# A change to a kernel

A Trainium2 kernel in raw Bass. Each change is traced through the code before it is run; then its result is given, and at the end why.

## The inputs

From the reference program:

~~~python
kernel_name = 'mk_prb_d1_jaxref_r4_11364c'
_drawn_inputs = setup_inputs
def setup_inputs(seed: int=0):
    np.random.seed(seed)
    _w = jnp.asarray
    def _L0_attn_setup():
        import jax, jax.numpy as jnp
        import numpy as np
        DIM = 256
        HEADS = 16
        HEAD_DIM = DIM // HEADS
        B, S = (4, 1024)
        key = jax.random.key(seed)
        ks = jax.random.split(key, 8)
        sc = 1.0 / np.sqrt(DIM)
        return {'x': jax.random.normal(ks[0], (B, S, DIM), dtype=jnp.float32), 'Wq': jax.random.normal(ks[1], (DIM, DIM), dtype=jnp.float32) * sc, 'Wk': jax.random.normal(ks[2], (DIM, DIM), dtype=jnp.float32) * sc, 'Wv': jax.random.normal(ks[3], (DIM, DIM), dtype=jnp.float32) * sc, 'Wp': jax.random.normal(ks[4], (DIM, DIM), dtype=jnp.float32) * sc, 'bp': jnp.zeros((DIM,), dtype=jnp.float32), 'conv_w': jax.random.normal(ks[5], (DIM, 3), dtype=jnp.float32) * (1.0 / np.sqrt(3.0)), 'conv_b': jnp.zeros((DIM,), dtype=jnp.float32)}
    _L0_attn_in = _L0_attn_setup()
    def _L0_ffn_setup():
        import jax, jax.numpy as jnp
        import numpy as np
        DIM = 256
        HIDDEN = 768
        SCALE = 1.0 / 127.0
        def _dequant(w_int, dtype):
            return w_int.astype(dtype) * jnp.asarray(SCALE, dtype)
        key = jax.random.key(seed)
        k_x, k_g, k_u, k_d = jax.random.split(key, 4)
        x = jax.random.normal(k_x, (4, 512, DIM), dtype=jnp.float32)
        w_gate = jax.random.randint(k_g, (HIDDEN, DIM), -127, 128, dtype=jnp.int32)
        w_up = jax.random.randint(k_u, (HIDDEN, DIM), -127, 128, dtype=jnp.int32)
        w_down = jax.random.randint(k_d, (DIM, HIDDEN), -127, 128, dtype=jnp.int32)
        return {'x': x, 'w_gate': w_gate, 'w_up': w_up, 'w_down': w_down}
    _L0_ffn_in = _L0_ffn_setup()
    _d = {'L0_attn_x': _L0_attn_in['x'], 'L0_attn_Wq': _L0_attn_in['Wq'], 'L0_attn_Wk': _L0_attn_in['Wk'], 'L0_attn_Wv': _L0_attn_in['Wv'], 'L0_attn_Wp': _L0_attn_in['Wp'], 'L0_attn_bp': _L0_attn_in['bp'], 'L0_attn_conv_w': _L0_attn_in['conv_w'], 'L0_attn_conv_b': _L0_attn_in['conv_b'], 'L0_ffn_w_gate': _L0_ffn_in['w_gate'], 'L0_ffn_w_up': _L0_ffn_in['w_up'], 'L0_ffn_w_down': _L0_ffn_in['w_down']}
    _x0 = _d['L0_attn_x']
    _d['L0_attn_x'] = jax.random.normal(jax.random.fold_in(jax.random.key(seed), 1), (8, 1024, 256), dtype=_x0.dtype)
    del _x0
    return _d
def setup_inputs(seed=0):
    import zlib
    import numpy as np
    out = dict(_drawn_inputs(seed))
    spreads = {'L0_attn_bp': (0.0, 2.0), 'L0_attn_conv_b': (0.0, 2.0)}
    factors = {'L0_attn_Wq': 64.0,
     'L0_attn_Wk': 64.0,
     'L0_attn_Wv': 64.0,
     'L0_attn_Wp': 8.0,
     'L0_attn_conv_w': 8.0}
    for name, (base, spread) in spreads.items():
        noise = np.random.default_rng([zlib.crc32(name.encode()), seed]).standard_normal(out[name].shape)
        drawn = base * np.exp(spread * noise) if base else spread * noise
        out[name] = jnp.asarray(drawn.astype(out[name].dtype))
    for name, factor in factors.items():
        out[name] = (out[name] * factor).astype(out[name].dtype)
    return out
~~~

## The kernel

This version passes the check below. Parts that the changes do not touch are left out, as marked.

~~~python
from contextlib import ExitStack
import concourse.bass as bass
from concourse import mybir
ALU = mybir.AluOpType
ACT = mybir.ActivationFunctionType
AX = mybir.AxisListType
F32 = mybir.dt.float32
F16 = mybir.dt.float16
I32 = mybir.dt.int32
P = 128
CHUNK = 512
TILES = CHUNK // P
PAIR = 2 * P
BANK = 512
HEADS = 16
EPS = 1e-5
FFN_SCALE = 1.0 / 127.0
EXPONENT = 0x7F800000
EXACT_INT = 2048.0
X_UP = 2.0 ** 10
W_UP = 2.0 ** 14
H_DOWN = 2.0 ** -20
TINY = 2.0 ** -96
WARM_UP = 14
D_BY_ACT = 4
X_SPLIT = 4
FIRST_X_SPLIT = 3
Y_SPLIT = (2, 3)
Y_PROJECT = 4
def build(nc, x, wqT, wkT, wvT, wpT, bp, conv_w, conv_b, wgT, wuT, wdT, out):
    NB, S, D = x.shape
    HID = wgT.shape[1]
    KT = D // P
    J = HID // P
    HPB = HEADS // KT
    HD = D // HEADS
    CB = S // CHUNK
    GROUP = 32
    G = P // GROUP
    AW = P + HPB
    VW = GROUP + 1
    assert CB == 2 and KT == 2 and TILES == 4 and KT * D == BANK and KT * PAIR == BANK
    x_v = x.rearrange("b (c i p) d -> (b c) p i d", c=CB, p=P)
    out_v = out.rearrange("b (c i p) d -> (b c) p i d", c=CB, p=P)
    def at(b, c, per_step, k):
        return b * (CB * per_step) + (c * per_step + k)
    with ExitStack() as ctx:
        def sb(name, shape, dt=F32):
            return ctx.enter_context(nc.sbuf_tensor(name, shape, dt))
        def sem(name):
            return ctx.enter_context(nc.semaphore(name))
# ... lines 52 to 65 left out
        ident = sb("ident", [P, P])
        head_mask = sb("head_mask", [P, P])
        half = sb("half", [P, TILES])
        GROUPS = [["k", "v", "q"], ["g", "u"], ["d", "cw", "cb", "p"]]
        COL = {n: i for i, n in enumerate(sum(GROUPS, []))}
# ... lines 71 to 80 left out
        def col(of, name):
            return of[:, COL[name]:COL[name] + 1]
# ... lines 83 to 108 left out
        q_sb = sb("q_sb", [P, CB, KT, CHUNK])
        first_acc = sb("first_acc", [P, KT, VW])
        whole_acc = sb("whole_acc", [P, KT, VW])
        state = sb("state", [P, KT, AW])
        den = sb("den", [P, 2, 2, KT, HPB])
        rden = sb("rden", [P, 2, 2, KT, HPB])
        attn = sb("attn", [P, TILES, D])
        first_q_relu = attn[:, :, :].rearrange("p (k i) d -> p k (i d)", k=KT)
        local = sb("local", [P, KT, S])
        y = sb("y", [P, KT, CHUNK])
        yh = sb("yh", [P, KT, CHUNK], F16)
# ... lines 120 to 126 left out
        ps = ctx.enter_context(nc.psum_tensor("ps", [P, 8, BANK], F32))
        def gate_bank(j):
            return 2 * ((j + 1) % 2)
        STATE = 6
        QKV = [4, 6]
        TURNED = [5, 7]
        MAX_BANK = [7, STATE, 7]
        SPREAD_COL = 2 * P
        FIRST_TURNED = [6, 5]
        FIRST_Q = 4
        WP = [4, 5]
        DOWN = [gate_bank(J - 2), 7]
        LAST_QKV = [[4, 6], [2, 0]]
        LAST_YT = [[4, 5], [2, 3]]
        LAST_WP = [[7, 4], [0, 1]]
        LAST_DOWN = [6, 5]
        def halves(bank):
            return ps[:, bank, :].rearrange("p (k n) -> p k n", k=2)
        w_in = {n: sem(f"w{n}_loaded") for n in ["q", "k", "v", "p", "g", "u", "d"]}
        small_in = sem("small_loaded")
        consts = sem("consts_made")
        ones_made = sem("ones_made")
# ... lines 149 to 176 left out
        acc_done, state_ready = sem("acc_done"), sem("state_ready")
        acc_kept = sem("acc_kept")
        q_done, q_parts, q_ready = sem("q_done"), sem("q_parts"), sem("q_ready")
        k_flipped, q_flipped, q_read = sem("k_flipped"), sem("q_flipped"), sem("q_read")
        qkv_done, den_kept, den_inv, attn_ready = sem("qkv_done"), sem("den_kept"), sem("den_inv"), sem("attn_ready")
        yT_done, y_ready, yh_ready, yl_ready = sem("yT_done"), sem("y_ready"), sem("yh_ready"), sem("yl_ready")
        wp_done, out_ready = sem("wp_done"), sem("out_ready")
        gu_done, silu_ready, hid_ready = sem("gu_done"), sem("silu_ready"), sem("hid_ready")
        hh_ready, hl_ready, down_done, res_ready = sem("hh_ready"), sem("hl_ready"), sem("down_done"), sem("res_ready")
# ... lines 186 to 199 left out
        def _(sp):
# ... lines 201 to 216 left out
            load_weights("u", wuT, ffn_rows("u", wuT))
            sp.dma_start(x_in[:, 1, :, :], x_v[1]).then_inc(x_loaded[1], 16)
            load_weights("d", wdT, ffn_rows("d", wdT))
            load_weights("p", wpT, w_raw["p"][:, :, :])
            sp.dma_start(cw_raw[:, :, :], conv_w.rearrange("(k p) t -> p k t", p=P)).then_inc(small_in, 16)
            sp.dma_start(cb_raw[:, :], conv_b.rearrange("(k p) -> p k", p=P),
                         allow_slow_non_contiguous=True).then_inc(small_in, 16)
            sp.dma_start(bp_sb[:, :], bp.rearrange("(o n) -> o n", o=1).broadcast_to([P, D])).then_inc(bias_in, 16)
            def fill_bias(c):
                sp.dma_start(xb[:, c, :, :],
                             bp_sb[:, :].unsqueeze(1).broadcast_to([P, TILES, D])).then_inc(xb_filled[c], 16)
            sp.wait_ge(bias_in, 16)
            for c in range(CB):
                fill_bias(c)
            def store(b, c):
                sp.wait_ge(out_ready, at(b, c, 2, 2))
                sp.dma_start(out_v[b * CB + c], out_sb[:, c, :, :]).then_inc(out_stored[c], 16)
            def store_pair(b, c, p):
                tiles = slice(2 * p, 2 * p + 2)
                sp.wait_ge(out_ready, at(b, c, 2, p + 1))
                sp.dma_start(out_v[b * CB + c][:, tiles, :], out_sb[:, c, tiles, :]).then_inc(out_stored[c], 16)
            def step(b, c, attend, ahead):
                if not (isinstance(b, int) and b == NB - 1):
                    sp.wait_ge(xn_ready, at(b, c, 2, 2))
                    if isinstance(b, int) and b == 0 and c == 0:
                        sp.wait_ge(first_normed, 1)
                    sp.dma_start(x_in[:, c, :, :], x_v[CB * b + (c + CB)]).then_inc(x_loaded[c], 16)
                if ahead:
                    turn_x(*((b, 1) if c == 0 else (b + 1, 0)))
                if attend:
                    store(b - 1, c)
                if not (isinstance(b, int) and b == NB - 1):
                    sp.wait_ge(res_ready, at(b, c, 2, 2))
                    fill_bias(c)
            run(sp, step)
            for c, p in ((0, 0), (0, 1), (1, 0)):
                store_pair(NB - 1, c, p)
            sp.wait_ge(out_ready, NB * CB * 2)
            sp.dma_start(out_v[NB * CB - 1][:, 2, :], out_sb[:, 1, 2, :]).then_inc(out_stored[1], 16)
            for c in range(CB):
                sp.wait_ge(out_stored[c], 16 * NB + 16 + 16 * c)
        @block.gpsimd
        def _(pool):
# ... lines 260 to 263 left out
            def normalise(c, i):
                return nc.gpsimd.tensor_scalar(xn[:, i, :], x_in[:, c, i, :], neg_mean[:, c, i:i + 1],
                                               rstd[:, c, i:i + 1], ALU.add, ALU.mult)
# ... lines 267 to 294 left out
            nc.gpsimd.memset(ones[:, :], 1.0).then_inc(consts, 1)
            nc.gpsimd.memset(ident[:, :], 0.0).then_inc(consts, 1)
            nc.gpsimd.memset(head_mask[:, :], 1.0).then_inc(consts, 1)
            nc.gpsimd.memset(v_sb[:, :, :, GROUP:VW], 1.0).then_inc(ones_made, 1)
            nc.gpsimd.memset(xT[:, 0, :, 0:1], 0.0).then_inc(ones_made, 1)
            nc.gpsimd.memset(xT[:, 1, :, CHUNK + 1:CHUNK + 2], 0.0).then_inc(ones_made, 1)
            pool.wait_ge(consts, 4)
            nc.gpsimd.affine_select(out=ident[:, :], in_=ident[:, :], compare_op=ALU.not_equal, fill=1.0,
                                    base=0, pattern=[[-1, P]], channel_multiplier=1).then_inc(consts, 1)
            hm = head_mask[:, :].rearrange("p (h e) -> p h e", h=HPB)
            nc.gpsimd.affine_select(out=hm, in_=hm, compare_op=ALU.is_ge, fill=0.0, base=0,
                                    pattern=[[-HD, HPB], [0, HD]], channel_multiplier=1).then_inc(consts, 1)
            pool.wait_ge(consts, 6)
            nc.gpsimd.affine_select(out=hm, in_=hm, compare_op=ALU.is_ge, fill=0.0, base=HD - 1,
                                    pattern=[[HD, HPB], [0, HD]], channel_multiplier=-1).then_inc(consts, 1)
            pool.wait_ge(ln_ready, 1)
            nc.gpsimd.tensor_tensor(rstd[:, 0, 0:2], var_eps[:, 0, 0:2], half[:, 0:2], ALU.pow).then_inc(first_rstd, 1)
# ... lines 312 to 391 left out
        def _(act):
# ... lines 393 to 427 left out
            def y_high(b, c, p):
                cols = slice(p * PAIR, (p + 1) * PAIR)
                act.wait_ge(y_ready, at(b, c, 2, p + 1))
                nc.scalar.activation(yh[:, :, cols], y[:, :, cols], ACT.Copy).then_inc(yh_ready, 1)
            def step(b, c, attend, ahead):
# ... lines 433 to 489 left out
                for j in range(J):
# ... lines 491 to 508 left out
                        hidden_high(3)
                    else:
                        hidden_high(j - 1)
                    if attend and j == (Y_SPLIT[0] if ahead else 0):
                        y_high(b - 1, c, 0)
                    if attend and j == (Y_SPLIT[1] if ahead else 1):
                        y_high(b - 1, c, 1)
                    if past and ahead and j == (X_SPLIT if attend else FIRST_X_SPLIT):
                        x_high(*((b, 1) if c == 0 else (b + 1, 0)))
# ... lines 518 to 538 left out
        def _(dve):
# ... lines 540 to 666 left out
            def attention_scales():
# ... lines 668 to 674 left out
                scale_op(nc.vector.tensor_scalar(y_up, part_c, W_UP / 2, None, ALU.mult))
                nc.vector.tensor_tensor(cb[:, :], cb_raw[:, :], y_up.broadcast_to([P, KT]), ALU.mult).then_inc(taps_made, 1)
                nc.vector.scalar_tensor_tensor(out=cw[:, :, :], in0=cw_raw[:, :, :], scalar=1.0 / X_UP,
                                               in1=y_up.unsqueeze(2).broadcast_to([P, KT, 3]), op0=ALU.mult,
                                               op1=ALU.mult).then_inc(taps_made, 1)
                nc.vector.scalar_tensor_tensor(out=attn_to_y, in0=col(power, "v"), scalar=1.0 / (X_UP * W_UP),
                                               in1=y_up, op0=ALU.mult, op1=ALU.mult)
            def queried(banks, p):
                return ps[:, banks[p]:banks[p] + 2, 0:KT * AW].rearrange("p i (k n) -> p i k n", n=AW)
            def normalise(b, c, p, banks):
                dve.wait_ge(qkv_done, at(b, c, 2, p + 1))
                if not (isinstance(b, int) and b == 0 and c == 0):
                    dve.wait_ge(attn_ready, at(b, c, 2, p - 1))
                nc.vector.tensor_scalar(den[:, p, :, :, :], queried(banks, p)[:, :, :, P:AW], 1e-6, None,
                                        ALU.max).then_inc(den_kept, 1)
                dve.wait_ge(den_kept, at(b, c, 2, p + 1))
                nc.vector.reciprocal(rden[:, p, :, :, :], den[:, p, :, :, :]).then_inc(den_inv, 1)
                if not (isinstance(b, int) and b == 0 and c == 0):
                    dve.wait_ge(yT_done, at(b, c, 2, p - 1))
                dve.wait_ge(den_inv, at(b, c, 2, p + 1))
                nc.vector.tensor_tensor(
                    attn[:, 2 * p:2 * p + 2, :].rearrange("p i (k h e) -> p i k h e", k=KT, h=HPB),
                    queried(banks, p)[:, :, :, 0:P].rearrange("p i k (h e) -> p i k h e", h=HPB),
                    rden[:, p, :, :, :].unsqueeze(4).broadcast_to([P, 2, KT, HPB, HD]),
                    ALU.mult).then_inc(attn_ready, 1)
            def put_y(b, c, p, banks):
                cols = slice(p * PAIR, (p + 1) * PAIR)
                dve.wait_ge(yT_done, at(b, c, 2, p + 1))
                if p == 0:
                    dve.wait_ge(conv_done, at(b, c, KT, KT))
                if not (isinstance(b, int) and b == 0 and c == 0):
                    dve.wait_ge(yl_ready, at(b, c, 2, p - 1))
                    dve.wait_ge(wp_done, at(b, c, 2, p - 1))
                nc.vector.scalar_tensor_tensor(out=y[:, :, cols], in0=halves(banks[p]), scalar=attn_to_y,
                                               in1=local[:, :, c * CHUNK + p * PAIR:c * CHUNK + (p + 1) * PAIR],
                                               op0=ALU.mult, op1=ALU.add).then_inc(y_ready, 1)
            def y_low(b, c, p):
                cols = slice(p * PAIR, (p + 1) * PAIR)
                dve.wait_ge(yh_ready, at(b, c, 2, p + 1))
                nc.vector.tensor_tensor(yl[:, :, cols], y[:, :, cols], yh[:, :, cols],
                                        ALU.subtract).then_inc(yl_ready, 1)
            def output(b, c, p, banks):
                dve.wait_ge(wp_done, at(b, c, 2, p + 1))
                dve.wait_ge(res_ready, at(b, c, 2, p + 1))
                if not (isinstance(b, int) and b == 0):
                    dve.wait_ge(out_stored[c], b * 16)
                nc.vector.scalar_tensor_tensor(out=out_sb[:, c, 2 * p:2 * p + 2, :], in0=halves(banks[p]),
                                               scalar=y_down, in1=res[:, c, 2 * p:2 * p + 2, :],
                                               op0=ALU.mult, op1=ALU.add).then_inc(out_ready, 1)
# ... lines 724 to 731 left out
            def tap(b, c, k, side):
                done, before = (left_tap, mid_tap) if side == 0 else (conv_done, left_tap)
                dve.wait_ge(before, at(b, c, KT, k + 1))
                here = local[:, k, c * CHUNK:(c + 1) * CHUNK]
                nc.vector.scalar_tensor_tensor(out=here, in0=xT[:, c, k, side:side + CHUNK],
                                               scalar=cw[:, k, side:side + 1], in1=here,
                                               op0=ALU.mult, op1=ALU.add).then_inc(done, 1)
            def step(b, c, attend, ahead):
# ... lines 740 to 756 left out
                def put_first_q():
                    dve.wait_ge(q_parts, 1)
                    dve.wait_ge(q_read, 1)
                    nc.vector.tensor_tensor(q_sb[:, 0, :, :], q_sb[:, 0, :, :], first_q_relu,
                                            ALU.add).then_inc(q_ready, 1)
                def put_q(b, c):
                    dve.wait_ge(q_parts, at(b, c, 1, 1))
                    dve.wait_ge(q_read, at(b, c, 1, 1))
                    nc.vector.tensor_tensor(q_sb[:, c, :, :], q_exp[:, :, :], q_relu[:, :, :],
                                            ALU.add).then_inc(q_ready, 1)
                def put_state():
                    dve.wait_ge(acc_done, at(b, c, 2, 2))
                    acc = ps[:, STATE, 0:KT * VW].rearrange("p (k n) -> p k n", k=KT)
                    if c == 0:
                        nc.vector.tensor_copy(first_acc[:, :, :], acc).then_inc(acc_kept, 1)
                        return
                    if isinstance(b, int) and b == 0:
                        dve.wait_ge(consts, 7)
                    dve.wait_ge(acc_kept, at(b, c, 1, 0))
                    nc.vector.tensor_tensor(whole_acc[:, :, :], first_acc[:, :, :], acc, ALU.add).then_inc(acc_kept, 1)
                    dve.wait_ge(acc_kept, at(b, c, 1, 1))
                    nc.vector.tensor_tensor(
                        state[:, :, 0:P].rearrange("p k (g n) -> p k g n", n=GROUP),
                        whole_acc[:, :, 0:GROUP].unsqueeze(2).broadcast_to([P, KT, G, GROUP]),
                        head_mask[:, :].rearrange("p (g n) -> p g n", n=GROUP).unsqueeze(1)
                        .broadcast_to([P, KT, G, GROUP]), ALU.mult)
                    nc.vector.tensor_tensor(state[:, :, P:AW],
                                            whole_acc[:, :, GROUP:VW].broadcast_to([P, KT, HPB]),
                                            head_mask[:, 0:P:HD].unsqueeze(1).broadcast_to([P, KT, HPB]),
                                            ALU.mult).then_inc(state_ready, 1)
                def hidden(j):
                    dve.wait_ge(silu_ready, at(b, c, J, j + 1))
                    if past or j >= 2:
                        dve.wait_ge(hl_ready, at(b, c, J, j - 1))
                    nc.vector.scalar_tensor_tensor(out=hid[:, j % 2, :], in0=act_g[:, j % 2, :], scalar=h_mul,
                                                   in1=ps[:, gate_bank(j) + 1, :], op0=ALU.mult,
                                                   op1=ALU.mult).then_inc(hid_ready, 1)
                def hidden_low(j):
                    dve.wait_ge(hh_ready, at(b, c, J, j + 1))
                    nc.vector.tensor_tensor(hl[:, j, :], hid[:, j % 2, :], hh[:, j, :],
                                            ALU.subtract).then_inc(hl_ready, 1)
                def put_res(p, banks):
                    dve.wait_ge(down_done, at(b, c, 2, p + 1))
                    dve.wait_ge(xb_summed[c], b * 16 + 16)
                    if attend:
                        dve.wait_ge(out_ready, at(b - 1, c, 2, p + 1))
                    nc.vector.scalar_tensor_tensor(out=res[:, c, 2 * p:2 * p + 2, :], in0=halves(banks[p]),
                                                   scalar=f_down, in1=xb[:, c, 2 * p:2 * p + 2, :],
                                                   op0=ALU.mult, op1=ALU.add).then_inc(res_ready, 1)
# ... lines 806 to 844 left out
                if attend and ahead:
                    stats(nb, ncx)
                if attend:
                    normalise(b - 1, c, 0, QKV)
                    normalise(b - 1, c, 1, QKV)
                    put_k(0)
                tap(pb, pc, 0, 2)
                tap(pb, pc, 1, 2)
                if attend:
                    put_k(1)
                    if isinstance(b, int) and b == 1 and c == 0:
                        put_q(0, 1)
                    relu_q()
                    put_y(b - 1, c, 0, TURNED)
                    put_y(b - 1, c, 1, TURNED)
                if ahead:
                    for j in range(J):
                        hidden(j)
                        if j == 0 and attend:
                            put_q(b, c)
                        elif j == 0:
                            put_first_q()
                        if j >= 1:
                            hidden_low(j - 1)
                        if attend and j == Y_SPLIT[0]:
                            y_low(b - 1, c, 0)
                        if attend and j == Y_SPLIT[1]:
                            y_low(b - 1, c, 1)
# ... lines 873 to 885 left out
                    put_res(1, DOWN)
                else:
                    hidden(0)
                    y_low(b - 1, c, 0)
                    hidden(1)
                    hidden_low(0)
                    y_low(b - 1, c, 1)
                    put_state()
                    hidden(2)
                    hidden_low(1)
                    output(b - 1, c, 0, WP)
                    hidden(3)
                    output(b - 1, c, 1, WP)
                    hidden_low(2)
                    put_q(b, c)
                    hidden(4)
                    hidden_low(3)
                    normalise(b, 0, 0, LAST_QKV[0])
                    hidden(5)
                    normalise(b, 0, 1, LAST_QKV[0])
                    put_y(b, 0, 0, LAST_YT[0])
                    hidden_low(4)
                    put_y(b, 0, 1, LAST_YT[0])
                    hidden_low(5)
                    normalise(b, 1, 0, LAST_QKV[1])
                    normalise(b, 1, 1, LAST_QKV[1])
                    put_res(0, LAST_DOWN)
                    output(b, 0, 0, LAST_WP[0])
                    put_y(b, 1, 0, LAST_YT[1])
                    put_y(b, 1, 1, LAST_YT[1])
                    output(b, 0, 1, LAST_WP[0])
                    y_low(b, 1, 0)
                    y_low(b, 1, 1)
# ... lines 919 to 923 left out
        def _(pe):
            def tiles_of(bank):
                return ps[:, bank, :].rearrange("p (i t) -> p i t", i=TILES)
            TERMS = [(0, 0), (1, 0), (0, 1)]
# ... lines 928 to 934 left out
            def warm(n):
                for _ in range(n):
                    nc.tensor.matmul(ps[:, 3, 0:P], ident[:, :], ident[:, :], start=True, stop=True)
# ... lines 938 to 966 left out
                    ins.then_inc(kv_done, 1)
            warm(WARM_UP)
            turn_first(0)
            def query(b, c, p, banks):
                if p == 0:
                    pe.wait_ge(state_ready, b + 1)
                    pe.wait_ge(q_ready, at(b, c, 1, 1))
                for i in (2 * p, 2 * p + 1):
                    for k in range(KT):
                        ins = nc.tensor.matmul(ps[:, banks[p] + i % 2, k * AW:(k + 1) * AW], q_sb[:, c, k, i * P:(i + 1) * P],
                                               state[:, k, :], start=True, stop=True)
                ins.then_inc(qkv_done, 1)
            def transpose_attn(b, c, p, banks):
                pe.wait_ge(attn_ready, at(b, c, 2, p + 1))
                for i in range(2):
                    for k in range(KT):
                        ins = nc.tensor.transpose(ps[:, banks[p], k * PAIR + i * P:k * PAIR + (i + 1) * P],
                                                  attn[:, 2 * p + i, k * P:(k + 1) * P], ident[:, :])
                ins.then_inc(yT_done, 1)
            def project_y(b, c, p, banks):
                pe.wait_ge(yl_ready, at(b, c, 2, p + 1))
                for i in range(2):
                    t = slice((2 * p + i) * P, (2 * p + i + 1) * P)
                    ins = three(ps[:, banks[p], i * D:(i + 1) * D], lambda s, k: (yh, yl)[s][:, k, t],
                                lambda m, k: p_w[m][:, k, :])
                ins.then_inc(wp_done, 1)
            def step(b, c, attend, ahead):
# ... lines 994 to 996 left out
                def project_kv(p):
                    pe.wait_ge(xh_turned, at(b, c, 16, 0))
                    if zero:
                        pe.wait_ge(k_hi, 1)
                        pe.wait_ge(v_hi, 1)
                    if p == 0:
                        pe.wait_ge(hid_ready, at(b, c - 1, J, J))
                    else:
                        pe.wait_ge(res_ready, at(b, c - 1, 2, 1))
                    for n, (s, m) in enumerate(TERMS):
                        if n == 1:
                            pe.wait_ge(xl_turned, at(b, c, 16, 0))
                        elif n == 2 and zero:
                            pe.wait_ge(kv_lo, 2)
                        for i in range(2):
                            for k in range(KT):
                                ins = nc.tensor.matmul(ps[:, 2 * p + i, :], x2[s][:, c, 2 * p + i, k, :], kv_w[m][:, k, :],
                                                       start=(n == 0 and k == 0),
                                                       stop=(n == len(TERMS) - 1 and k == KT - 1))
                    ins.then_inc(kv_done, 1)
                def accumulate(p):
                    pe.wait_ge(k_ready, at(b, c, 2, p + 1))
                    pe.wait_ge(v_ready, at(b, c, 2, p + 1))
                    if p == 0 and past:
                        pe.wait_ge(acc_kept, at(b, c, 1, 0))
                    if p == 0 and attend:
                        pe.wait_ge(attn_ready, at(b - 1, c, 2, 2))
                    for i in (2 * p, 2 * p + 1):
                        for k in range(KT):
                            for g in range(G):
                                rows = slice(g * GROUP, (g + 1) * GROUP)
                                ins = nc.tensor.matmul(ps[rows, STATE, k * VW:(k + 1) * VW],
                                                       k_sb[:, i, k * P + g * GROUP:k * P + (g + 1) * GROUP],
                                                       v_sb[:, i, k * G + g, :], start=(i == 0 and k == 0),
                                                       stop=(i == TILES - 1), skip_group_check=True,
                                                       tile_position=(0, g * GROUP))
                    ins.then_inc(acc_done, 1)
# ... lines 1034 to 1045 left out
                def gate_up(j):
                    if j == 0:
                        pe.wait_ge(v_ready, at(b, c, 2, 2))
                    elif j == 1 and not past:
                        pe.wait_ge(v_ready, 1)
                    elif j == 1:
                        pe.wait_ge(q_read, at(b, c, 1, 1))
                    else:
                        pe.wait_ge(hid_ready, at(b, c, J, j - 1))
                    for n, w in enumerate((g_w, u_w)):
                        dst = tiles_of(gate_bank(j) + n)
                        cols = slice(j * P, (j + 1) * P)
                        for k in range(KT):
                            nc.tensor.matmul(dst, w[0][:, k, cols], xh[:, c, :, k, :], start=(k == 0), stop=False)
                    with pe.If(is_wide["gate_up"]):
                        pe.wait_ge(gate_up_lo, 2)
                        for n, w in enumerate((g_w, u_w)):
                            for k in range(KT):
                                nc.tensor.matmul(tiles_of(gate_bank(j) + n), w[1][:, k, j * P:(j + 1) * P],
                                                 xh[:, c, :, k, :], start=False, stop=False)
                    for n, w in enumerate((g_w, u_w)):
                        for k in range(KT):
                            ins = nc.tensor.matmul(tiles_of(gate_bank(j) + n), w[0][:, k, j * P:(j + 1) * P],
                                                   xl[:, c, :, k, :], start=False, stop=(k == KT - 1))
                    ins.then_inc(gu_done, 1)
# ... lines 1071 to 1097 left out
                if not past:
# ... lines 1099 to 1126 left out
                    is_wide["down"] = pe.value_load(wide[0:1, 2:3].bitcast(I32))
                    pe.wait_ge(hid_ready, J - 1)
                    pe.wait_ge(d_hi, 2)
                    down(0, DOWN)
                    down(1, DOWN)
                    return
                project_kv(0)
                if attend:
                    pe.wait_ge(res_ready, at(b, c - 1, 2, 2))
                    pe.wait_ge(acc_kept, at(b, c, 1, 0))
                    query(b - 1, c, 0, QKV)
                    query(b - 1, c, 1, QKV)
                project_kv(1)
                project_q()
                accumulate(0)
                if attend:
                    transpose_attn(b - 1, c, 0, TURNED)
                    transpose_attn(b - 1, c, 1, TURNED)
                accumulate(1)
                gate_up(0)
                gate_up(1)
                if isinstance(b, int) and b == 1 and c == 0:
                    pe.wait_ge(p_hi, 1)
                    pe.wait_ge(p_lo, 1)
                if ahead:
# ... lines 1152 to 1155 left out
                    if attend:
                        project_y(b - 1, c, 1, WP)
                    pe.wait_ge(hid_ready, at(b, c, J, J - 1))
                    down(0, DOWN)
                    if past and not attend:
                        pe.wait_ge(res_ready, at(b, c - 1, 2, 2))
                    down(1, DOWN)
                else:
                    first, second = 0, 1
                    gate_up(2)
                    project_y(b - 1, c, 0, WP)
                    gate_up(3)
                    project_y(b - 1, c, 1, WP)
                    gate_up(4)
                    pe.wait_ge(out_ready, at(b - 1, c, 2, 2))
                    query(b, first, 0, LAST_QKV[0])
                    query(b, first, 1, LAST_QKV[0])
                    gate_up(5)
                    pe.wait_ge(hid_ready, at(b, c, J, J - 1))
                    query(b, second, 0, LAST_QKV[1])
                    transpose_attn(b, first, 0, LAST_YT[0])
                    pe.wait_ge(hid_ready, at(b, c, J, J))
                    query(b, second, 1, LAST_QKV[1])
                    transpose_attn(b, first, 1, LAST_YT[0])
                    down(0, LAST_DOWN)
                    project_y(b, first, 0, LAST_WP[0])
                    project_y(b, first, 1, LAST_WP[0])
                    transpose_attn(b, second, 0, LAST_YT[1])
                    transpose_attn(b, second, 1, LAST_YT[1])
                    down(1, LAST_DOWN)
                    project_y(b, second, 0, LAST_WP[1])
                    project_y(b, second, 1, LAST_WP[1])
            is_wide = {}
            run(pe, step)
_T = ["L0_attn_Wq", "L0_attn_Wk", "L0_attn_Wv", "L0_attn_Wp", "L0_ffn_w_gate", "L0_ffn_w_up", "L0_ffn_w_down"]
_INS = ["L0_attn_x", "L0_attn_Wq", "L0_attn_Wk", "L0_attn_Wv", "L0_attn_Wp", "L0_attn_bp", "L0_attn_conv_w",
        "L0_attn_conv_b", "L0_ffn_w_gate", "L0_ffn_w_up", "L0_ffn_w_down"]
def kernel(**inputs):
# ... lines 1194 to 1199 left out
    for name in _INS:
# ... lines 1201 to 1203 left out
        args.append(nc.dram_tensor(f"in_{name}_dram", a.shape, _mybir.dt.from_np(a.dtype), kind="ExternalInput").ap())
    x = arrays["in_L0_attn_x_dram"]
    out = nc.dram_tensor("out_0_dram", x.shape, _mybir.dt.from_np(x.dtype), kind="ExternalOutput").ap()
# ... lines 1207 to 1210 left out
~~~

## The check

Each version is built for the chip and then run in the instruction-level simulator with its race detector on. The run must end, and the outputs must be finite and agree with the reference within bounds. A version can fail by a data race, a semaphore race, a deadlock, NaN or inf, wrong values, a read of memory that it has not written, or a refusal by the build. The simulator fills memory that was never written with NaN and refuses most reads of bytes that still belong to an earlier tile. The race detector takes semaphore waits and drains, with what follows from them, as order. Queue order serves between TensorE's matmuls and transposes, except in the row-tile case below; on another engine it does not order a compute instruction's write after an earlier compute instruction's read, whatever the distance. It also counts as data races, when nothing orders them, two engines on one PSUM bank and 32-partition quadrant, reads included; two matmuls from different row tiles of one tiling mode into one bank and quadrant; and two Pool instructions in which different Q7 cores both read or both write the same 16 partitions, the cores being counted from each operand's start partition. A wait on an engine's compute instruction covers its earlier compute instructions. Most reads of SBUF or PSUM bytes last written under another tensor's name are refused, padding included.

## Change 1, to the kernel above

~~~diff
--- before.py
+++ after.py
@@ -37,13 +37,15 @@
     CB = S // CHUNK
     GROUP = 32
     G = P // GROUP
-    AW = P + HPB
+    DEN_TOKENS = CHUNK // 2
     VW = GROUP + 1
     assert CB == 2 and KT == 2 and TILES == 4 and KT * D == BANK and KT * PAIR == BANK
     x_v = x.rearrange("b (c i p) d -> (b c) p i d", c=CB, p=P)
     out_v = out.rearrange("b (c i p) d -> (b c) p i d", c=CB, p=P)
     def at(b, c, per_step, k):
         return b * (CB * per_step) + (c * per_step + k)
+    def side_of(b):
+        return 1 if isinstance(b, int) and b == NB - 1 else 0
     with ExitStack() as ctx:
         def sb(name, shape, dt=F32):
             return ctx.enter_context(nc.sbuf_tensor(name, shape, dt))
@@ -109,11 +111,12 @@
         q_sb = sb("q_sb", [P, CB, KT, CHUNK])
         first_acc = sb("first_acc", [P, KT, VW])
         whole_acc = sb("whole_acc", [P, KT, VW])
-        state = sb("state", [P, KT, AW])
-        den = sb("den", [P, 2, 2, KT, HPB])
-        rden = sb("rden", [P, 2, 2, KT, HPB])
-        attn = sb("attn", [P, TILES, D])
-        first_q_relu = attn[:, :, :].rearrange("p (k i) d -> p k (i d)", k=KT)
+        state = sb("state", [P, 2, KT, P])
+        key_sums = sb("key_sums", [P, 2, KT, GROUP])
+        den = sb("den", [P, DEN_TOKENS])
+        rden = sb("rden", [P, CB, DEN_TOKENS])
+        over_den = sb("over_den", [P, CB, KT, CHUNK])
+        first_q_relu = over_den[:, 1, :, :]
         local = sb("local", [P, KT, S])
         y = sb("y", [P, KT, CHUNK])
         yh = sb("yh", [P, KT, CHUNK], F16)
@@ -128,17 +131,17 @@
         def gate_bank(j):
             return 2 * ((j + 1) % 2)
         STATE = 6
-        QKV = [4, 6]
-        TURNED = [5, 7]
+        DEN = 4
+        NUM = [5, 7]
         MAX_BANK = [7, STATE, 7]
         SPREAD_COL = 2 * P
         FIRST_TURNED = [6, 5]
         FIRST_Q = 4
         WP = [4, 5]
         DOWN = [gate_bank(J - 2), 7]
-        LAST_QKV = [[4, 6], [2, 0]]
-        LAST_YT = [[4, 5], [2, 3]]
-        LAST_WP = [[7, 4], [0, 1]]
+        LAST_DEN = STATE
+        LAST_NUM = [[4, 7], [2, 3]]
+        LAST_WP = [[0, 1], [4, 7]]
         LAST_DOWN = [6, 5]
         def halves(bank):
             return ps[:, bank, :].rearrange("p (k n) -> p k n", k=2)
@@ -178,8 +181,10 @@
         acc_kept = sem("acc_kept")
         q_done, q_parts, q_ready = sem("q_done"), sem("q_parts"), sem("q_ready")
         k_flipped, q_flipped, q_read = sem("k_flipped"), sem("q_flipped"), sem("q_read")
-        qkv_done, den_kept, den_inv, attn_ready = sem("qkv_done"), sem("den_kept"), sem("den_inv"), sem("attn_ready")
-        yT_done, y_ready, yh_ready, yl_ready = sem("yT_done"), sem("y_ready"), sem("yh_ready"), sem("yl_ready")
+        den_done, den_kept, den_inv = sem("den_done"), sem("den_kept"), sem("den_inv")
+        den_spread = [sem(f"den{c}_spread") for c in range(CB)]
+        q_divided, num_done = sem("q_divided"), sem("num_done")
+        y_ready, yh_ready, yl_ready = sem("y_ready"), sem("yh_ready"), sem("yl_ready")
         wp_done, out_ready = sem("wp_done"), sem("out_ready")
         gu_done, silu_ready, hid_ready = sem("gu_done"), sem("silu_ready"), sem("hid_ready")
         hh_ready, hl_ready, down_done, res_ready = sem("hh_ready"), sem("hl_ready"), sem("down_done"), sem("res_ready")
@@ -228,6 +233,14 @@
             sp.wait_ge(bias_in, 16)
             for c in range(CB):
                 fill_bias(c)
+            def spread_den(b, c):
+                sp.wait_ge(den_inv, at(b, c, 1, 1))
+                for k in range(KT):
+                    for h in range(2):
+                        rows = slice((2 * k + h) * GROUP, (2 * k + h) * GROUP + HPB)
+                        sp.dma_start(over_den[:, c, k, h * DEN_TOKENS:(h + 1) * DEN_TOKENS],
+                                     rden[rows, c, :].unsqueeze(1).broadcast_to([HPB, HD, DEN_TOKENS])
+                                     ).then_inc(den_spread[c], 16)
             def store(b, c):
                 sp.wait_ge(out_ready, at(b, c, 2, 2))
                 sp.dma_start(out_v[b * CB + c], out_sb[:, c, :, :]).then_inc(out_stored[c], 16)
@@ -236,6 +249,11 @@
                 sp.wait_ge(out_ready, at(b, c, 2, p + 1))
                 sp.dma_start(out_v[b * CB + c][:, tiles, :], out_sb[:, c, tiles, :]).then_inc(out_stored[c], 16)
             def step(b, c, attend, ahead):
+                if attend:
+                    spread_den(b - 1, c)
+                if not ahead:
+                    spread_den(b, 0)
+                    spread_den(b, 1)
                 if not (isinstance(b, int) and b == NB - 1):
                     sp.wait_ge(xn_ready, at(b, c, 2, 2))
                     if isinstance(b, int) and b == 0 and c == 0:
@@ -298,6 +316,7 @@
             nc.gpsimd.memset(v_sb[:, :, :, GROUP:VW], 1.0).then_inc(ones_made, 1)
             nc.gpsimd.memset(xT[:, 0, :, 0:1], 0.0).then_inc(ones_made, 1)
             nc.gpsimd.memset(xT[:, 1, :, CHUNK + 1:CHUNK + 2], 0.0).then_inc(ones_made, 1)
+            nc.gpsimd.memset(key_sums[:, :, :, :], 0.0).then_inc(ones_made, 1)
             pool.wait_ge(consts, 4)
             nc.gpsimd.affine_select(out=ident[:, :], in_=ident[:, :], compare_op=ALU.not_equal, fill=1.0,
                                     base=0, pattern=[[-1, P]], channel_multiplier=1).then_inc(consts, 1)
@@ -679,33 +698,29 @@
                                                op1=ALU.mult).then_inc(taps_made, 1)
                 nc.vector.scalar_tensor_tensor(out=attn_to_y, in0=col(power, "v"), scalar=1.0 / (X_UP * W_UP),
                                                in1=y_up, op0=ALU.mult, op1=ALU.mult)
-            def queried(banks, p):
-                return ps[:, banks[p]:banks[p] + 2, 0:KT * AW].rearrange("p i (k n) -> p i k n", n=AW)
-            def normalise(b, c, p, banks):
-                dve.wait_ge(qkv_done, at(b, c, 2, p + 1))
+            def divide_one(b, c, bank, cols):
+                dve.wait_ge(den_done, at(b, c, 1, 1))
                 if not (isinstance(b, int) and b == 0 and c == 0):
-                    dve.wait_ge(attn_ready, at(b, c, 2, p - 1))
-                nc.vector.tensor_scalar(den[:, p, :, :, :], queried(banks, p)[:, :, :, P:AW], 1e-6, None,
-                                        ALU.max).then_inc(den_kept, 1)
-                dve.wait_ge(den_kept, at(b, c, 2, p + 1))
-                nc.vector.reciprocal(rden[:, p, :, :, :], den[:, p, :, :, :]).then_inc(den_inv, 1)
-                if not (isinstance(b, int) and b == 0 and c == 0):
-                    dve.wait_ge(yT_done, at(b, c, 2, p - 1))
-                dve.wait_ge(den_inv, at(b, c, 2, p + 1))
-                nc.vector.tensor_tensor(
-                    attn[:, 2 * p:2 * p + 2, :].rearrange("p i (k h e) -> p i k h e", k=KT, h=HPB),
-                    queried(banks, p)[:, :, :, 0:P].rearrange("p i k (h e) -> p i k h e", h=HPB),
-                    rden[:, p, :, :, :].unsqueeze(4).broadcast_to([P, 2, KT, HPB, HD]),
-                    ALU.mult).then_inc(attn_ready, 1)
+                    dve.wait_ge(den_inv, at(b, c, 1, 0))
+                nc.vector.tensor_scalar(den[:, :], ps[:, bank, cols], 1e-6, None, ALU.max).then_inc(den_kept, 1)
+                if not (isinstance(b, int) and b == 0):
+                    dve.wait_ge(den_spread[c], b * 64)
+                dve.wait_ge(den_kept, at(b, c, 1, 1))
+                nc.vector.reciprocal(rden[:, c, :], den[:, :]).then_inc(den_inv, 1)
+            def divide_q(b, c):
+                dve.wait_ge(den_spread[c], b * 64 + 64)
+                nc.vector.tensor_tensor(q_sb[:, c, :, :], q_sb[:, c, :, :], over_den[:, c, :, :],
+                                        ALU.mult).then_inc(q_divided, 1)
             def put_y(b, c, p, banks):
                 cols = slice(p * PAIR, (p + 1) * PAIR)
-                dve.wait_ge(yT_done, at(b, c, 2, p + 1))
+                dve.wait_ge(num_done, at(b, c, 1, 1))
                 if p == 0:
                     dve.wait_ge(conv_done, at(b, c, KT, KT))
                 if not (isinstance(b, int) and b == 0 and c == 0):
                     dve.wait_ge(yl_ready, at(b, c, 2, p - 1))
                     dve.wait_ge(wp_done, at(b, c, 2, p - 1))
-                nc.vector.scalar_tensor_tensor(out=y[:, :, cols], in0=halves(banks[p]), scalar=attn_to_y,
+                both = ps[:, banks[0]:banks[1] + 1:banks[1] - banks[0], cols]
+                nc.vector.scalar_tensor_tensor(out=y[:, :, cols], in0=both, scalar=attn_to_y,
                                                in1=local[:, :, c * CHUNK + p * PAIR:c * CHUNK + (p + 1) * PAIR],
                                                op0=ALU.mult, op1=ALU.add).then_inc(y_ready, 1)
             def y_low(b, c, p):
@@ -772,15 +787,16 @@
                         return
                     if isinstance(b, int) and b == 0:
                         dve.wait_ge(consts, 7)
+                        dve.wait_ge(ones_made, 4)
                     dve.wait_ge(acc_kept, at(b, c, 1, 0))
                     nc.vector.tensor_tensor(whole_acc[:, :, :], first_acc[:, :, :], acc, ALU.add).then_inc(acc_kept, 1)
                     dve.wait_ge(acc_kept, at(b, c, 1, 1))
                     nc.vector.tensor_tensor(
-                        state[:, :, 0:P].rearrange("p k (g n) -> p k g n", n=GROUP),
+                        state[:, side_of(b), :, :].rearrange("p k (g n) -> p k g n", n=GROUP),
                         whole_acc[:, :, 0:GROUP].unsqueeze(2).broadcast_to([P, KT, G, GROUP]),
                         head_mask[:, :].rearrange("p (g n) -> p g n", n=GROUP).unsqueeze(1)
                         .broadcast_to([P, KT, G, GROUP]), ALU.mult)
-                    nc.vector.tensor_tensor(state[:, :, P:AW],
+                    nc.vector.tensor_tensor(key_sums[:, side_of(b), :, 0:HPB],
                                             whole_acc[:, :, GROUP:VW].broadcast_to([P, KT, HPB]),
                                             head_mask[:, 0:P:HD].unsqueeze(1).broadcast_to([P, KT, HPB]),
                                             ALU.mult).then_inc(state_ready, 1)
@@ -845,8 +861,7 @@
                 if attend and ahead:
                     stats(nb, ncx)
                 if attend:
-                    normalise(b - 1, c, 0, QKV)
-                    normalise(b - 1, c, 1, QKV)
+                    divide_one(b - 1, c, DEN, slice(0, DEN_TOKENS))
                     put_k(0)
                 tap(pb, pc, 0, 2)
                 tap(pb, pc, 1, 2)
@@ -855,17 +870,19 @@
                     if isinstance(b, int) and b == 1 and c == 0:
                         put_q(0, 1)
                     relu_q()
-                    put_y(b - 1, c, 0, TURNED)
-                    put_y(b - 1, c, 1, TURNED)
+                    divide_q(b - 1, c)
                 if ahead:
                     for j in range(J):
                         hidden(j)
-                        if j == 0 and attend:
-                            put_q(b, c)
-                        elif j == 0:
+                        if j == 0 and not attend:
                             put_first_q()
                         if j >= 1:
                             hidden_low(j - 1)
+                        if j == 1 and attend:
+                            put_y(b - 1, c, 0, NUM)
+                            put_y(b - 1, c, 1, NUM)
+                        if j == 5 and attend:
+                            put_q(b, c)
                         if attend and j == Y_SPLIT[0]:
                             y_low(b - 1, c, 0)
                         if attend and j == Y_SPLIT[1]:
@@ -886,33 +903,35 @@
                     put_res(1, DOWN)
                 else:
                     hidden(0)
-                    y_low(b - 1, c, 0)
+                    put_state()
                     hidden(1)
                     hidden_low(0)
-                    y_low(b - 1, c, 1)
-                    put_state()
+                    put_y(b - 1, c, 0, NUM)
+                    put_y(b - 1, c, 1, NUM)
                     hidden(2)
                     hidden_low(1)
-                    output(b - 1, c, 0, WP)
+                    put_q(b, c)
+                    divide_one(b, 0, LAST_DEN, slice(DEN_TOKENS, 2 * DEN_TOKENS))
+                    y_low(b - 1, c, 0)
                     hidden(3)
-                    output(b - 1, c, 1, WP)
                     hidden_low(2)
-                    put_q(b, c)
+                    y_low(b - 1, c, 1)
+                    divide_one(b, 1, LAST_DEN, slice(0, DEN_TOKENS))
                     hidden(4)
                     hidden_low(3)
-                    normalise(b, 0, 0, LAST_QKV[0])
+                    output(b - 1, c, 0, WP)
                     hidden(5)
-                    normalise(b, 0, 1, LAST_QKV[0])
-                    put_y(b, 0, 0, LAST_YT[0])
                     hidden_low(4)
-                    put_y(b, 0, 1, LAST_YT[0])
+                    output(b - 1, c, 1, WP)
+                    divide_q(b, 0)
                     hidden_low(5)
-                    normalise(b, 1, 0, LAST_QKV[1])
-                    normalise(b, 1, 1, LAST_QKV[1])
+                    put_y(b, 0, 0, LAST_NUM[0])
+                    put_y(b, 0, 1, LAST_NUM[0])
+                    divide_q(b, 1)
                     put_res(0, LAST_DOWN)
+                    put_y(b, 1, 0, LAST_NUM[1])
                     output(b, 0, 0, LAST_WP[0])
-                    put_y(b, 1, 0, LAST_YT[1])
-                    put_y(b, 1, 1, LAST_YT[1])
+                    put_y(b, 1, 1, LAST_NUM[1])
                     output(b, 0, 1, LAST_WP[0])
                     y_low(b, 1, 0)
                     y_low(b, 1, 1)
@@ -967,22 +986,21 @@
                     ins.then_inc(kv_done, 1)
             warm(WARM_UP)
             turn_first(0)
-            def query(b, c, p, banks):
-                if p == 0:
-                    pe.wait_ge(state_ready, b + 1)
-                    pe.wait_ge(q_ready, at(b, c, 1, 1))
-                for i in (2 * p, 2 * p + 1):
-                    for k in range(KT):
-                        ins = nc.tensor.matmul(ps[:, banks[p] + i % 2, k * AW:(k + 1) * AW], q_sb[:, c, k, i * P:(i + 1) * P],
-                                               state[:, k, :], start=True, stop=True)
-                ins.then_inc(qkv_done, 1)
-            def transpose_attn(b, c, p, banks):
-                pe.wait_ge(attn_ready, at(b, c, 2, p + 1))
-                for i in range(2):
-                    for k in range(KT):
-                        ins = nc.tensor.transpose(ps[:, banks[p], k * PAIR + i * P:k * PAIR + (i + 1) * P],
-                                                  attn[:, 2 * p + i, k * P:(k + 1) * P], ident[:, :])
-                ins.then_inc(yT_done, 1)
+            def denominators(b, c, bank, at_col):
+                pe.wait_ge(state_ready, b + 1)
+                pe.wait_ge(q_ready, at(b, c, 1, 1))
+                for k in range(KT):
+                    for h in range(2):
+                        g = (2 * k + h) * GROUP
+                        ins = nc.tensor.matmul(ps[g:g + GROUP, bank, at_col:at_col + DEN_TOKENS], key_sums[:, side_of(b), k, :],
+                                               q_sb[:, c, k, h * DEN_TOKENS:(h + 1) * DEN_TOKENS], start=True, stop=True,
+                                               tile_position=(0, g))
+                ins.then_inc(den_done, 1)
+            def numerators(b, c, banks):
+                pe.wait_ge(q_divided, at(b, c, 1, 1))
+                for k in range(KT):
+                    ins = nc.tensor.matmul(ps[:, banks[k], :], state[:, side_of(b), k, :], q_sb[:, c, k, :], start=True, stop=True)
+                ins.then_inc(num_done, 1)
             def project_y(b, c, p, banks):
                 pe.wait_ge(yl_ready, at(b, c, 2, p + 1))
                 for i in range(2):
@@ -1019,8 +1037,6 @@
                     pe.wait_ge(v_ready, at(b, c, 2, p + 1))
                     if p == 0 and past:
                         pe.wait_ge(acc_kept, at(b, c, 1, 0))
-                    if p == 0 and attend:
-                        pe.wait_ge(attn_ready, at(b - 1, c, 2, 2))
                     for i in (2 * p, 2 * p + 1):
                         for k in range(KT):
                             for g in range(G):
@@ -1133,18 +1149,15 @@
                 project_kv(0)
                 if attend:
                     pe.wait_ge(res_ready, at(b, c - 1, 2, 2))
-                    pe.wait_ge(acc_kept, at(b, c, 1, 0))
-                    query(b - 1, c, 0, QKV)
-                    query(b - 1, c, 1, QKV)
+                    denominators(b - 1, c, DEN, 0)
                 project_kv(1)
                 project_q()
                 accumulate(0)
+                gate_up(0)
+                accumulate(1)
+                gate_up(1)
                 if attend:
-                    transpose_attn(b - 1, c, 0, TURNED)
-                    transpose_attn(b - 1, c, 1, TURNED)
-                accumulate(1)
-                gate_up(0)
-                gate_up(1)
+                    numerators(b - 1, c, NUM)
                 if isinstance(b, int) and b == 1 and c == 0:
                     pe.wait_ge(p_hi, 1)
                     pe.wait_ge(p_lo, 1)
@@ -1161,30 +1174,26 @@
                         pe.wait_ge(res_ready, at(b, c - 1, 2, 2))
                     down(1, DOWN)
                 else:
-                    first, second = 0, 1
                     gate_up(2)
+                    denominators(b, 0, LAST_DEN, DEN_TOKENS)
+                    gate_up(3)
+                    denominators(b, 1, LAST_DEN, 0)
+                    gate_up(4)
                     project_y(b - 1, c, 0, WP)
-                    gate_up(3)
+                    gate_up(5)
                     project_y(b - 1, c, 1, WP)
-                    gate_up(4)
+                    pe.wait_ge(out_ready, at(b - 1, c, 2, 1))
+                    numerators(b, 0, LAST_NUM[0])
+                    pe.wait_ge(hid_ready, at(b, c, J, J))
+                    pe.wait_ge(den_kept, at(b, c, 1, 1))
+                    down(0, LAST_DOWN)
+                    numerators(b, 1, LAST_NUM[1])
+                    project_y(b, 0, 0, LAST_WP[0])
+                    project_y(b, 0, 1, LAST_WP[0])
                     pe.wait_ge(out_ready, at(b - 1, c, 2, 2))
-                    query(b, first, 0, LAST_QKV[0])
-                    query(b, first, 1, LAST_QKV[0])
-                    gate_up(5)
-                    pe.wait_ge(hid_ready, at(b, c, J, J - 1))
-                    query(b, second, 0, LAST_QKV[1])
-                    transpose_attn(b, first, 0, LAST_YT[0])
-                    pe.wait_ge(hid_ready, at(b, c, J, J))
-                    query(b, second, 1, LAST_QKV[1])
-                    transpose_attn(b, first, 1, LAST_YT[0])
-                    down(0, LAST_DOWN)
-                    project_y(b, first, 0, LAST_WP[0])
-                    project_y(b, first, 1, LAST_WP[0])
-                    transpose_attn(b, second, 0, LAST_YT[1])
-                    transpose_attn(b, second, 1, LAST_YT[1])
                     down(1, LAST_DOWN)
-                    project_y(b, second, 0, LAST_WP[1])
-                    project_y(b, second, 1, LAST_WP[1])
+                    project_y(b, 1, 0, LAST_WP[1])
+                    project_y(b, 1, 1, LAST_WP[1])
             is_wide = {}
             run(pe, step)
 _T = ["L0_attn_Wq", "L0_attn_Wk", "L0_attn_Wv", "L0_attn_Wp", "L0_ffn_w_gate", "L0_ffn_w_up", "L0_ffn_w_down"]
~~~

### Trace

1. Hunks in order.
   - Sizes: `AW` is replaced by `DEN_TOKENS`=256, and `side_of` is 1 only for b=7.
   - SBUF: `attn`, the old `den`/`rden` and the old `state` go. New are two-sided `state` and `key_sums`, `den`, `rden`, and `over_den`, whose half 1 is `first_q_relu`.
   - Banks: DEN=4, NUM=[5,7], LAST_DEN=6, LAST_NUM=[[4,7],[2,3]], LAST_WP=[[0,1],[4,7]].
   - Semaphores: `den_done`, `den_spread[c]`, `q_divided` and `num_done` replace `qkv_done`, `attn_ready` and `yT_done`.
   - SP: `spread_den`, four DMAs, runs at the head of each attending step, and twice more in the last.
   - Pool: `key_sums` memset, making `ones_made` 4.
   - DVE: `divide_one`, `divide_q`, a new `put_y`, `put_state` by side, `put_q` moved to j==5, `put_y` moved to j==1, and a reordered last step.
   - PE: `denominators`, `numerators`, `gate_up(0)` ahead of `accumulate(1)`, and a reordered last step.
   - ACT: no hunk.

2. Layout. `denominators` writes partitions g..g+31 for g=(2k+h)*32 from a [128,32] stationary and a [128,256] moving operand at column tile g. The four matmuls cover all 128 partitions of 256 columns, so `den` reads written bytes. `key_sums` columns 8..31 are zero from the memset, and `dve.wait_ge(ones_made, 4)` orders the DVE write after it; the zeros clamp to 1e-6, so the reciprocal is finite. `spread_den` reads rows g..g+7, each repeated HD=16 times: 8*16=128 partitions, head h' landing on 16h'..16h'+15. The source steps partitions only in dim 0 and its repeat has step 0, which the Trainium skill's DMA page allows for a source. Whether the builder accepts [8,16,256] against [128,256] is not printed; the element counts agree at 32768.

3. Is `over_den` or `rden` reused too soon? Each (b,c) adds 4*16=64 to `den_spread[c]`. `divide_q` waits for b*64+64, the full count, and `divide_one` waits for b*64 before rewriting `rden[:, c]`. The next DMA into `over_den[:, c]` follows a `den_inv` that is later on DVE than the previous `divide_q`. `put_first_q` reads half 1 in step (0,1), long before `spread_den(0, 1)`. These orders hold.

4. `q_sb` in place: `divide_q` follows `den_spread`, hence `den_done`, hence `denominators`, which waited for `q_ready`. `put_q(b, c)` overwrites it after `put_y(b-1, c, 0)` has waited on `num_done`. For (1,0) that is `put_y` at j=1 and `put_q` at j=5. `put_q(0,1)` takes `q_ready` to 2 in step (1,0), ahead of `denominators(0,1)` in step (1,1). What `relu_q` waits on is left out.

5. PSUM in a middle step. DEN bank 4 is free after `res_ready` of the previous step, and bank 7 (old DOWN[1]) by the same wait. `project_y(…,0)` into bank 4 waits for `yl_ready`, after `divide_one`. Bank 6 no longer carries attention, so the dropped `attn_ready` wait before `accumulate(0)` has nothing left to guard; the `acc_kept` wait stays. `gate_up(0)` uses banks 2,3 and waits for both `v_ready`, which do not need `accumulate(1)`. Strided bank slices 5:8:2, 4:8:3 and 2:4:1 select [5,7], [4,7] and [2,3].

6. State sides: in the last step `put_state` may precede `numerators(6,1)`, but writes side 1 while those read side 0. In other c=1 steps `put_y` precedes it, if `put_state` sits in the omitted lines after the loop.

7. SP in the last step: `spread_den(6,1)`, `(7,0)` and `(7,1)` precede `store(6,1)`. Does DVE need that store before `divide_one(7,1)`? `output(6,1,…)` waits for `out_stored[1]` ≥ 96, from the stores up to b=5, so no circle arises there.

8. ACT against the moved `put_y`, middle step: `y_high(b-1,c,0)` stands at j=Y_SPLIT[0]=2, and DVE puts y after `hidden(1)` and `hidden_low(0)`. DVE needs silu 0 and 1 and high part 0, all available by ACT's j=1. The order is good.

9. The same for the last step, b=7, c=1, ahead false. ACT keeps `if attend and j == (Y_SPLIT[0] if ahead else 0): y_high(b - 1, c, 0)`, so at j=0 it waits for `y_ready` ≥ at(6,1,2,1)=27. Earlier chunks give 26. The 27th comes from `put_y(6,1,0,NUM)`. Before the change that call stood ahead of `hidden(0)`. Now DVE runs `hidden(0)`, `put_state()`, `hidden(1)`, `hidden_low(0)`, and only then `put_y`. `hidden(1)` waits for `silu_ready` ≥ at(7,1,6,2), the second SiLU of this step.

10. Could ACT issue silu 1 before that `y_high`? The call is in left-out lines of the loop over j. The printed tail has `hidden_high(j - 1)` in iteration j, fitting silu j then high part j-1, and nothing printed shows a SiLU issued one iteration early. With that reading ACT sits in j=0 for `y_ready` 27, DVE in `hidden(1)` for silu 1, and neither moves. Even if silu 1 were early, `hidden_low(0)` needs `hh_ready` for j=0, and `hidden_high(0)` belongs to iteration 1 by the printed line, after `y_high` of iteration 0. So the circle closes through `dve.wait_ge(hh_ready, at(b, c, J, j + 1))` as well, short of an omitted special case that runs it earlier.

11. Remaining last-step bank 6. `denominators(7,0)` writes columns 256..511 and `denominators(7,1)` columns 0..255 of the same bank and quadrants. DVE order is `put_q(7,1)`, then `divide_one(7,0)`, which reads bank 6. PE's waits before the second write are `gate_up(3)`'s for `hidden(1)`, `state_ready` 8 and `q_ready` 16, all met before that DVE read. The `den_kept` wait comes only before `down(0)`. This is a PSUM bank conflict between PE write and DVE read with no order, columns notwithstanding. It lies after `put_q(7,1)`, hence after `hidden(1)` and `put_y` on DVE.

12. Other last-step banks: `numerators(7,0)` into [4,7] follows `out_ready` for bank 4, and bank 7 was read by `put_y(6,1)`. `down(1)` in bank 5 follows the second `out_ready`. `project_y(7,1)` into [4,7] follows `yl_ready` of the second chunk. No fault there.

13. Weighing: two faults in the last step. The circle ACT `y_high` → DVE `put_y` → `hidden(1)`/`hidden_low(0)` → ACT comes before bank 6 is contended, and it blocks on every schedule. The bank 6 race would be met first only if the omitted ACT lines lift the circle. The forecast is a hang in step (7,1).

Verdict before the run: it deadlocks (chance of passing: 4 in 100).

### Result

The version deadlocked.

~~~text
DeadlockException: Deadlock detected!
simulate(): machine quiescent with 14 timeline(s) still parked — deadlock:
  Core 0: ACT waits for DVE, DVE waits for ACT.
  The program has branches, so an instruction said to be still to come may never run.
  Core 0: ACT is stuck at I-1095 (Activation, kernel.py:450): y_ready (Sem196) is 26 and must be >= 27. DVE I-2118 (TensorScalarPtr, kernel.py:723) would add 1, but comes 5 instructions after I-2110, where DVE is stuck; 5 more instructions would add to it.
  Core 0: DVE is stuck at I-2110 (EventSemaphore, just before kernel.py:807): silu_ready (Sem202) is 91 and must be >= 92. ACT I-1098 (Activation, kernel.py:490) would add 1, but comes 2 instructions after I-1095, where ACT is stuck; 4 more instructions would add to it.
  Core 0: PL is stuck at I-480 (EventSemaphore, just before kernel.py:404): tap_scaled (Sem208) is 0 and must be >= 1. ACT I-1115 (Activation, kernel.py:445) would add 1, but comes 12 instructions after I-1095, where ACT is stuck; 3 more instructions would add to it.
  Core
~~~

## Trying a fix

Steps 9 and 10: ACT needs `y_ready` 27 but has 26, while DVE needs `silu_ready` 92 but has 91. The last step's `y_high` must follow SiLU 1 and high part 0, as Y_SPLIT provides. Step 11's bank-6 race needs a `den_kept` wait. The message is cut.

~~~diff
--- before.py
+++ after.py
@@ -529,7 +529,7 @@
                     else:
                         hidden_high(j - 1)
-                    if attend and j == (Y_SPLIT[0] if ahead else 0):
+                    if attend and j == Y_SPLIT[0]:
                         y_high(b - 1, c, 0)
-                    if attend and j == (Y_SPLIT[1] if ahead else 1):
+                    if attend and j == Y_SPLIT[1]:
                         y_high(b - 1, c, 1)
                     if past and ahead and j == (X_SPLIT if attend else FIRST_X_SPLIT):
@@ -1178,4 +1178,5 @@
                     denominators(b, 0, LAST_DEN, DEN_TOKENS)
                     gate_up(3)
+                    pe.wait_ge(den_kept, at(b, 0, 1, 1))
                     denominators(b, 1, LAST_DEN, 0)
                     gate_up(4)
~~~

At j=2 and j=3 the SiLUs and high parts that DVE needs are already issued, and both `y_low` calls come late enough. `den_kept` 15 needs only PE work issued earlier, so the new wait closes no circle. The risk is ACT's left-out tail: if it wants `y_ready` for chunk (7,0) before `hidden_high(5)`, the DVE order with `hidden_low(5)` ahead of `put_y(b, 0, 0, ...)` stops again. A race hidden by the stop is also possible. Chance of passing: 57 in 100.

The patched version passed the check.

The run confirms the patched version as a whole, in the simulator and not on a chip. The `y_high` edit cures the circle and costs nothing of the change; the `den_kept` wait was not tested alone. That wait holds `denominators(b, 1, ...)` until `divide_one(b, 0, ...)` has read bank 6. `put_q` was already ahead of it, through the wait for `q_ready` 16. The forecast's risk in ACT's tail was a guess at left-out lines and did not occur.

## Why change 1 failed

Each engine takes its own stream in order, and neither wait can be met. Before the change, both `put_y` calls stood ahead of `hidden(0)` on DVE, so ACT could ask for them at j=0 and j=1. A chip would hang too (not run); the Trainium skill's page on debugging hangs names unsatisfiable semaphore waits as a cause.

The trace in hindsight. The forecast was right, by the true cause; steps 9 and 10 decided it. Step 10 rested on the left-out ACT loop for where SiLU 1 is issued; the message settles it, placing I-1098 two instructions after I-1095. Step 6 relied on an unseen place for `put_state`, and step 2 left the DMA's shape acceptance open; the program built, and the patched version passed. Step 11's second fault, `denominators(7,1)` writing bank 6 while `divide_one(7,0)` may read it, was not reported in the failing run. The code bears it out. In the patched version that wait orders the read before the write.

To carry over. When a producing call is moved later in one engine's stream, check that no wait now ahead of it needs something that the consuming engine issues only after its own wait for that producer. Do so separately for each branch, such as the last step here, that carries its own position constants.
